# A change to a kernel

A Trainium2 kernel in raw Bass. Each change is traced through the code before it is run; then its result is given, and at the end why.

## The inputs

From the reference program:

~~~python
kernel_name = 'mk_audio_tower_d1_tok_aud1d256_r4_f6013a'
~~~

The reference program's inputs, by name, type and shape:

~~~text
x: float32 [16, 4000]
L0_attn_Wq: float32 [64, 512]
L0_attn_Wk: float32 [64, 512]
L0_attn_Wv: float32 [64, 512]
L0_attn_Wo: float32 [512, 64]
L0_ffn_sW1: float32 [64, 64]
L0_ffn_sb1: float32 [64]
L0_ffn_sW2: float32 [64, 128]
L0_ffn_sb2: float32 [128]
L0_ffn_sW3: float32 [128, 64]
L0_ffn_sb3: float32 [64]
L0_ffn_eW1: float32 [4, 64, 128]
L0_ffn_eb1: float32 [4, 128]
L0_ffn_eW2: float32 [4, 128, 64]
L0_ffn_eb2: float32 [4, 64]
L0_ffn_eW3: float32 [4, 64, 64]
L0_ffn_eb3: float32 [4, 64]
L0_ffn_gW: float32 [64, 4]
L0_ffn_gb: float32 [4]
~~~

## The kernel

This version passes the check below. Parts that the changes do not touch are left out, as marked.

~~~python
from contextlib import ExitStack
import numpy as np
import concourse.bass as bass
from concourse import mybir
ALU = mybir.AluOpType
ACT = mybir.ActivationFunctionType
F32 = mybir.dt.float32
F16 = mybir.dt.float16
I32 = mybir.dt.int32
AX_X = mybir.AxisListType.X
NB, NS = 16, 4000
UP, WIN = 4, 64
HOP = WIN // UP
NW = (UP * (NS - 1) + 1 - WIN) // WIN + 1
P = (NW + 1) // 2
TAP = 2 * HOP + 3
TAPS = 36
NBIN = WIN // 2 + 1
F, H, E = WIN, 8, 4
R = F // 2
NG = NB // 2
TB = 2 * P
TG = 2 * TB
# ... lines 24 to 31 stand in the diff
    for name, n in sizes:
# ... lines 33 to 39 stand in the diff
                   ("b1", E + 1), ("b2", 3), ("gb", E), ("b3", 2 * F)])
NV = 4 * E + 2
KV = 72
def constants():
    a = -0.75
    cf = np.zeros((128, NCF), np.float32)
    for c in range(2):
        for i in range(HOP):
            for j in range(UP):
                for k in range(4):
# ... lines 50 to 58 stand in the diff
            cf[c * WIN + n, at + NBIN + k - 1] = 0.5 * np.sin(2 * np.pi * n * k / WIN)
    for r in range(4):
        at = CF["fold4"][0] + r * R
        for k in range(R):
            cf[k, at + k] += 1
            cf[R, at + k] -= 2 if k else 1
            if k:
                cf[F - k, at + k] += 1
    for c in range(2):
        for v in range(2, 4):
            cf[c * NV + v * E:c * NV + v * E + E, CF["minus_low"][0]] = -1
        cf[c * NV + 4 * E + 1, CF["minus_low"][0]] = -1
    ch = np.zeros((128, NCH), np.float16)
    ch[:, slice(*CH["ident"])] = np.eye(128)
    for pair in range(2):
        for c in range(2):
            for v in range(2):
                for e in range(2):
                    at = CH["spread"][0] + (2 * pair + c) * 128 + e * F
                    ch[c * NV + v * E + 2 * pair + e, at:at + F] = 1
    return cf, ch
def build(nc, x, cf_in, ch_in, wa_in, wf_in, out, y_dram):
    with ExitStack() as ctx:
        def sb(name, shape, dt=F32):
            return ctx.enter_context(nc.sbuf_tensor(name, shape, dt))
        def sem(name):
            return ctx.enter_context(nc.semaphore(name))
        cf = sb("cf", [128, NCF])
        ch = sb("ch", [128, NCH], F16)
        wa = sb("wa", [F, NWA])
        wf = sb("wf", [128, NWF])
        area = sb("area", [128, 3 * NB * P + 2 * NB * F])
        tapsT = area[:, 0:NB * P]
        poly = area[:, NB * P:2 * NB * P]
        gauss = area[:, 2 * NB * P:3 * NB * P]
        spec2 = area[0:P, 3 * NB * P:].rearrange("p (t f) -> p t f", f=F)
        H1 = area[:, 0:2 * (E + 1) * TG].rearrange("p (s e n) -> p s e n", s=2, e=E + 1)
        H2 = area[:, 2 * (E + 1) * TG:2 * (E + 4) * TG].rearrange("p (s k n) -> p s k n", s=2, k=3)
        square7 = sb("square7", [128, NB * P])
        mag = sb("mag", [P, NB * 2, NBIN + 1])
        masked = sb("masked", [P, NB * 2, NBIN])
        dist = sb("dist", [P, NB * 2, NBIN])
        tok = sb("tok", [P, NB * 2, F])
        norm = sb("norm", [P, 8, NB * 2])
        xn = sb("xn", [P, NB * 2, R])
# ... lines 104 to 110 stand in the diff
        scoreW = sb("scoreW", [128, H, 2, R], F16)
        scoreP = sb("scoreP", [128, 2, 4, R], F16)
        outW = sb("outW", [128, 2, F])
        XT = sb("XT", [128, 3, TG], F16)
        YP = sb("YP", [128, 2, 2, 2, TG], F16)
        YS = sb("YS", [128, 3, H, TG], F16)
        probs = sb("probs", [P, 3, 4, TB])
        ZS = sb("ZS", [128, 2, 2, TG])
        h2 = sb("h2", [P, NB * 2, F])
# ... lines 120 to 124 left out
        X2T = sb("X2T", [128, NG, TG], F16)
# ... lines 126 to 130 left out
        gt = sb("gt", [P, 5, NB, E])
        gs = sb("gs", [P, 8, NB])
        w16 = sb("w16", [P, NB, KV], F16)
        WT = sb("WT", [KV, NB, P], F16)
        H2r = sb("H2r", [128, 2, 2, TG])
        res = sb("res", [P, 2, 2, 2, F])
        ps = ctx.enter_context(nc.psum_tensor("ps", [128, 8, 512], F32))
        def half_bank(n, rows, tiles):
            return ps[0:rows, n, :].bitcast(F16)[:, 0:tiles * 128].rearrange("p (t n) -> p t n", t=tiles)
        ident16 = ch[:, slice(*CH["ident"])]
        interp_in, const_in, const16_in, attn_w_in, ffn_w_in = (
# ... lines 142 to 149 stand in the diff
                             "wout_mm", "wout_cp"))
        xn_pool = sem("xn_pool")
        xs0_done, xs_pool, half_set, square_done, rstd_done = (
            sem(s) for s in ("xs0_done", "xs_pool", "half_set", "square_done", "rstd_done"))
        xt_mm, xt_cp, y_mm, y_hi, y_lo = (sem(s) for s in ("xt_mm", "xt_cp", "y_mm", "y_hi", "y_lo"))
        y_out = [[sem(f"y_out{i}_{k}") for k in range(2)] for i in range(2)]
        y_in = [[sem(f"y_in{i}_{k}") for k in range(2)] for i in range(3)]
        yd_mm, yd_hi, yd_lo = (sem(s) for s in ("yd_mm", "yd_hi", "yd_lo"))
        s_mm, s_act, z_mm, z_cp = (sem(s) for s in ("s_mm", "s_act", "z_mm", "z_cp"))
        ao_mm, h2_done = (sem(s) for s in ("ao_mm", "h2_done"))
        mirrored, packed = sem("mirrored"), sem("packed")
        ln_dve, ln_pool, x2s_done, x2t_mm, x2t_cp = (sem(s) for s in ("ln_dve", "ln_pool", "x2s_done", "x2t_mm", "x2t_cp"))
        w1_split, gate_mm, gate_dve, gate_act, b3_hi = (
            sem(s) for s in ("w1_split", "gate_mm", "gate_dve", "gate_act", "b3_hi"))
        route_done, wt_mm, wt_cp = (sem(s) for s in ("route_done", "wt_mm", "wt_cp"))
        l1_mm, l1_act, l1_dve, l2_mm, l2_act = (sem(s) for s in ("l1_mm", "l1_act", "l1_dve", "l2_mm", "l2_act"))
        wb_mm, mix_done, l3_mm, res_done = (
            sem(s) for s in ("wb_mm", "mix_done", "l3_mm", "res_done"))
        out_done = [sem("out_done0"), sem("out_done1")]
# ... lines 169 to 174 stand in the diff
        def stage_read(eng, g, k):
            eng.wait_ge(y_in[g % 3][k], 64 * ((g - 1) // 3 + 1))
# ... lines 177 to 187 stand in the diff
                    stage_read(sp, g - 3, k)
                sp.wait_ge(y_lo, 2 * g + k - 1)
                sp.dma_start(y_dram[g % 3][:, :, k, :], YP[:, g % 2, :, k, :]).then_inc(y_out[g % 2][k], 16)
            def read_back(g, k):
                sp.wait_ge(y_out[g % 2][k], 16 * ((g + 1) // 2))
                if g >= 3:
                    sp.wait_ge(s_mm, 8 * (g - 3) + 4 * (k + 1))
                stage = y_dram[g % 3]
                for hl in range(2):
                    for copy in range(2):
                        row = 64 * hl + R * copy
                        src = bass.AP(stage.tensor, stage.offset + (2 * hl + k) * TG,
                                      [[4 * TG, R], [R * 4 * TG, 4], [1, TG]])
                        sp.dma_start(YS[row:row + R, g % 3, 4 * k:4 * k + 4, :], src).then_inc(y_in[g % 3][k], 16)
# ... lines 202 to 206 left out
            for g in range(NG):
                sp.wait_ge(res_done, g + 1)
                sp.dma_start(out[2 * g:2 * g + 2, 0:NW - 1, :].rearrange("b (p c) f -> p b (c f)", c=2),
                             res[0:P - 1, g % 2].rearrange("p b c f -> p b (c f)")).then_inc(out_done[g % 2], 16)
                sp.dma_start(out[2 * g:2 * g + 2, NW - 1, :].rearrange("(a b) f -> a b f", a=1),
                             res[P - 1:P, g % 2, :, 0, :]).then_inc(out_done[g % 2], 16)
            for k in range(2):
                sp.wait_ge(out_done[k], 32 * (NG // 2))
        @block.tensor
        def _(pe):
            mm = nc.tensor.matmul
            def keep_warm(count):
                for _ in range(count):
# ... lines 220 to 256 stand in the diff
                       wqT[k0:k0 + F, h // 2, :], wkT[k0:k0 + F, h // 2, :].unsqueeze(1).broadcast_to([F, 2, R]),
                       start=True, stop=True)
            t.then_inc(wprod_mm, 1)
            keep_warm(6)
            pe.wait_ge(wv_cp, 1)
            for h in range(H):
                at = R * (h % 4)
                t = mm(ps[at:at + R, 2, (h // 4) * F:(h // 4 + 1) * F], wvT[:, h, :],
                       wa[:, WA["o"][0] + h * F:WA["o"][0] + (h + 1) * F], start=True, stop=True)
            t.then_inc(wout_mm, 1)
            keep_warm(6)
            def x_transpose(g):
                if g == 0:
                    pe.wait_ge(xs0_done, 1)
                    pe.wait_ge(const16_in, 16)
# ... lines 272 to 281 left out
                xt = half_bank(7 if g else 1, 128, 4)
                for i in range(4):
                    for c in range(4):
                        t = nc.tensor.transpose(xt[R * c:R * c + R, i, 0:P], xs[:, 4 * g + i, R * (c % 2):R * (c % 2) + R],
                                                ident16[0:P, 0:P])
                t.then_inc(xt_mm, 1)
            def y_project(g, k):
# ... lines 289 to 307 stand in the diff
                (bb, half), cj = unit_of[t // 2], t % 2
                if g >= 1 and cj == 0 and bb == 0:
                    stage_read(pe, g, half)
                if n >= 2:
                    pe.wait_ge(s_act, n - 1)
                if g == 0:
# ... lines 314 to 320 stand in the diff
                                          XT[F * j:F * j + F, 0, key:key + P],
                                          YS[F * j:F * j + F, 0, 2 * pair + hl, bb * TB:(bb + 1) * TB],
                                          start=(hl == 0), stop=(hl == 1))
                    last.then_inc(s_mm, 1)
                    return
                for j in range(2):
                    for c in range(4):
                        k0, k1 = R * c, min(R * c + R, P)
                        last = mm(ps[k0:k1, 2 * (n % 2) + j, 0:TG].rearrange("p (h n) -> p h n", h=2),
                                  XT[:, g % 3, (2 * bb + cj) * P + k0:(2 * bb + cj) * P + k1],
                                  YS[:, g % 3, 4 * half + 2 * j:4 * half + 2 * j + 2, bb * TB:(bb + 1) * TB],
                                  start=True, stop=True)
                last.then_inc(s_mm, 1)
            def mix(n):
                g, t = divmod(n, 8)
                u, cj = t // 2, t % 2
                bb, half = unit_of[u]
                keys = P - cj
                pe.wait_ge(s_act, n + 1)
                if cj == 0 and 4 * g + u >= 2:
                    pe.wait_ge(z_cp, 4 * g + u - 1)
# ... lines 342 to 348 stand in the diff
                              start=(cj == 0), stop=(cj == 1))
                last.then_inc(z_mm, 1)
            def attn_out(g):
                pe.wait_ge(z_cp, 4 * g + 4)
                for t in range(4):
                    for half in range(2):
                        for c in range(4):
                            q0, q1 = R * c, min(R * c + R, P)
                            last = mm(ps[q0:q1, 7, t * F:(t + 1) * F], ZS[:, g % 2, half, t * P + q0:t * P + q1],
                                      outW[:, half, :], start=(half == 0), stop=(half == 1))
                last.then_inc(ao_mm, 1)
            def x2_transpose(g):
# ... lines 361 to 365 left out
                for i in range(4):
                    for c in range(4):
                        last = nc.tensor.transpose(xt[R * c:R * c + R, i, 0:P], x2s[:, g % 2, i, R * c:R * c + R],
                                                   ident16[0:P, 0:P])
                last.then_inc(x2t_mm, 1)
            def gates(r):
                bank = 6 + r
# ... lines 373 to 376 left out
                for i in range(NB):
                    row = NB * r + i
                    last = mm(ps[0:P, bank, 2 * i * E:2 * (i + 1) * E],
                              X2T[:, row // 4, (row % 4) * P:(row % 4 + 1) * P],
                              wg[:].rearrange("p k e -> p (k e)"), start=True, stop=True)
                last.then_inc(gate_mm, 1)
            def routing_T(r):
                pe.wait_ge(route_done, r + 1)
                pe.wait_ge(w16_set, 1)
                wt = half_bank(6 + r, KV, 8)
                for b in range(8):
# ... lines 388 to 403 stand in the diff
                    y_project(2, n - 7)
                if t == (3 if g == 1 else 1) and 1 <= g < NG - 2:
                    x_transpose(g + 2)
                if t == (4 if g == 1 else 2) and 1 <= g < NG - 2:
                    y_project(g + 2, 0)
                if t == (5 if g == 1 else 4) and 1 <= g < NG - 2:
                    y_project(g + 2, 1)
# ... lines 411 to 422 left out
            def layer1(g, e):
# ... lines 424 to 430 left out
                for k, w in enumerate((w1h, w1l)):
                    for c in range(2):
                        if e < E:
                            last = mm(ps[F * c:F * c + F, n % 3, 0:TG], w[:, e * 128 + F * c:e * 128 + F * c + F],
                                      X2T[:, g, :], start=(k == 0), stop=(k == 1))
                        else:
                            last = mm(ps[F * c:F * c + F, n % 3, 0:TB].rearrange("p (b n) -> p b n", b=2),
# ... lines 438 to 441 left out
            def layer2(g, k):
                if g >= 1 and k == 0:
                    pe.wait_ge(l2_act, 3 * g)
                if k < 2:
# ... lines 446 to 448 left out
                    for j in range(2):
                        e = 2 * k + j
                        last = mm(ps[F * j:F * j + F, 3 + k, 0:TG],
                                  wf[:, WF["w2"][0] + e * F:WF["w2"][0] + (e + 1) * F], H1[:, g % 2, e, :],
                                  start=True, stop=True)
                else:
                    pe.wait_ge(l2_act, 3 * g + 2)
                    pe.wait_ge(l1_dve, 2 * g + 2)
                    for m in range(2):
                        for c in range(2):
                            at = WF["w2s"][0] + F * m
                            last = mm(ps[F * m:F * m + F, 3 + c, 0:TB], wf[F * c:F * c + F, at:at + F],
                                      H1[F * c:F * c + F, g % 2, E, 0:TB], start=True, stop=True)
                last.then_inc(l2_mm, 1)
            def spread(g, k):
# ... lines 464 to 468 left out
                for c in range(2):
                    for e in range(2):
                        at = CH["spread"][0] + (2 * k + c) * 128 + F * e
                        o = ps[F * e:F * e + F, 5, 0:TG].rearrange("p (b c n) -> p b c n", b=2, c=2)[:, :, c, :]
                        last = mm(o, ch[0:KV, at:at + F], WT[:, 2 * g:2 * g + 2, :], start=True, stop=True)
                last.then_inc(wb_mm, 1)
            def layer3(g):
# ... lines 476 to 479 left out
                for t in range(4):
                    b, c = divmod(t, 2)
                    for q0, q1 in ((0, F), (F, P)):
                        mm(ps[q0:q1, OUT_BANK[g], t * F:(t + 1) * F], WT[:, 2 * g + b, q0:q1], b3s[:, c * F:(c + 1) * F],
                           start=True, stop=False)
                    for k in range(3):
                        for q0, q1 in ((0, F), (F, P)):
                            last = mm(ps[q0:q1, OUT_BANK[g], t * F:(t + 1) * F],
# ... lines 488 to 533 left out
        def parts(rows):
            return xs[:, rows, 0:R], xs[:, rows, R:2 * R], xn[:, rows, :]
        dve1_at = {}
        gate_at = {}
        class Steps:
            def __init__(self, eng, s):
                self.eng, self.s, self.n = eng, s, 0
            def done(self, ins):
                ins.then_inc(self.s, 1)
                self.n += 1
                return self.n
            def wait(self, n=None):
                self.eng.wait_ge(self.s, self.n if n is None else n)
# ... lines 547 to 563 stand in the diff
            def peaks(rows):
                return mag[:, rows, NBIN:NBIN + 1].broadcast_to([P, rows.stop - rows.start, NBIN])
            def power(rows, q):
                dve.wait_ge(sq_done, q)
                dve1_at["power", rows.start] = st.done(
                    v.tensor_tensor(spec2[:, rows, 1:NBIN - 1], spec2[:, rows, 1:NBIN - 1],
                                    spec2[:, rows, NBIN:F], ALU.add))
            def over(rows):
                dve1_at["over", rows.start] = st.done(
                    v.scalar_tensor_tensor(masked[:, rows, :], peaks(rows), -ALPHA, mag[:, rows, 0:NBIN],
                                           ALU.mult, ALU.add))
            def distance(rows):
                st.wait(st.done(v.tensor_tensor(masked[:, rows, :], masked[:, rows, :], mag[:, rows, 0:NBIN], ALU.mult)))
                dve1_at["dist", rows.start] = st.done(
                    v.scalar_tensor_tensor(dist[:, rows, :], peaks(rows), -BETA, masked[:, rows, :],
                                           ALU.mult, ALU.add))
            power(first, 1)
            st.wait()
            dve1_at["peak"] = st.done(
                v.tensor_reduce(spec2[:, first, NBIN], spec2[:, first, 0:NBIN], AX_X, ALU.max))
            power(second, 2)
            power(rest, 4)
# ... lines 586 to 592 stand in the diff
            dve.wait_ge(act1, 3)
            distance(first)
            dve.wait_ge(act1, 4)
            distance(others)
            def soft_minimum(rows):
                st.wait()
                dve1_at["token", rows.start] = st.done(
                    v.tensor_tensor(tok[:, rows, 0:NBIN], masked[:, rows, :], dist[:, rows, :], ALU.subtract))
            def total(rows, of):
                st.wait()
                st.done(v.tensor_tensor(norm[:, 1, rows], of[:, rows, 0], of[:, rows, R], ALU.add))
                st.wait(st.done(v.tensor_reduce(norm[:, 0, rows], of[:, rows, 0:NBIN], AX_X, ALU.add)))
                st.done(v.scalar_tensor_tensor(norm[:, 2, rows], norm[:, 0, rows], 2.0, norm[:, 1, rows],
                                               ALU.mult, ALU.subtract))
            def centre(rows):
                st.wait()
                dve1_at["centred", rows.start] = st.done(
                    v.scalar_tensor_tensor(mag[:, rows, 0:NBIN], wide(2, rows, NBIN, norm), -1.0 / F,
                                           tok[:, rows, 0:NBIN], ALU.mult, ALU.add))
# ... lines 612 to 614 left out
            def variance(rows):
                st.wait()
                dve1_at["variance", rows.start] = st.done(
                    v.tensor_scalar(norm[:, 3, rows], norm[:, 2, rows], 1.0 / F, EPS, ALU.mult, ALU.add))
# ... lines 619 to 626 left out
            low = scoreW[F:128].rearrange("p (i s) r f -> p i (s r f)", i=2)
# ... lines 628 to 631 left out
            rows = slice(0, 4)
            dve.wait_ge(rstd_done, 1)
            st.wait(st.done(v.tensor_tensor(xn[:, rows, :], mag[:, rows, 0:R], wide(4, rows, R, norm), ALU.mult)))
# ... lines 635 to 637 left out
            def x_take(g):
                dve.wait_ge(xt_mm, g + 1)
                if g >= 3:
                    dve.wait_ge(s_mm, 8 * (g - 2))
                v.tensor_copy(XT[:, g % 3, :].rearrange("p (t n) -> p t n", t=4),
                              half_bank(7 if g else 1, 128, 4)[:, :, 0:P]).then_inc(xt_cp, 1)
            def y_take(g, k):
# ... lines 645 to 648 left out
                if g >= 2:
                    v.tensor_copy(YP[:, g % 2, 0, k, :], ps[:, y_bank(g, k), 0:TG]).then_inc(y_hi, 1)
                dve.wait_ge(y_hi, m + 1)
                v.tensor_tensor(YP[:, g % 2, 1, k, :], ps[:, y_bank(g, k), 0:TG], YP[:, g % 2, 0, k, :],
                                ALU.subtract).then_inc(y_lo, 1)
            def z_take(g, u):
                bb, half = unit_of[u]
# ... lines 656 to 658 left out
                v.tensor_copy(ZS[:, g % 2, half, bb * TB:(bb + 1) * TB],
                              ps[:, 4 + bb, half * TB:(half + 1) * TB]).then_inc(z_cp, 1)
            def add_attention(g):
                rows = slice(4 * g, 4 * g + 4)
                dve.wait_ge(ao_mm, g + 1)
                dve.wait_ge(mirrored, 2)
                v.scalar_tensor_tensor(h2[:, rows, :], ps[0:P, 7, 0:4 * F].rearrange("p (t f) -> p t f", f=F), 0.0,
                                       tok[:, rows, :], ALU.max, ALU.add).then_inc(h2_done, 1)
            def centre2(g):
                rows = slice(4 * g, 4 * g + 4)
                dve.wait_ge(h2_done, g + 1)
                v.tensor_reduce(lnst[:, 0, :], h2[:, rows, :], AX_X, ALU.add).then_inc(ln_dve, 1)
# ... lines 671 to 673 left out
                v.scalar_tensor_tensor(ln[:], lnst[:, 0, :].unsqueeze(2).broadcast_to([P, 4, F]), -1.0 / F,
                                       h2[:, rows, :], ALU.mult, ALU.add).then_inc(ln_dve, 1)
            def squares2(g):
                dve.wait_ge(ln_pool, 5 * g + 1)
                v.tensor_reduce(lnst[:, 2, :], lnsq[:], AX_X, ALU.add).then_inc(ln_dve, 1)
# ... lines 679 to 685 left out
            def per_token(row):
                return gs[:, row].unsqueeze(2).broadcast_to([P, NB, E])
            def gate_logits(r):
# ... lines 689 to 691 left out
                gb = wf[0:P, slice(*WF["gb"])].unsqueeze(1).broadcast_to([P, NB, E])
                step(v.tensor_reduce(gt[:, 0], ps[0:P, 6 + r, 0:2 * NB * E].rearrange("p (t k e) -> p t e k", k=2, e=E),
                                     AX_X, ALU.add))
                step(v.tensor_tensor(gt[:, 0], gt[:, 0], gb, ALU.add))
# ... lines 696 to 698 left out
            def gate_softmax(r):
# ... lines 700 to 702 left out
                gst.done(v.tensor_reduce(gs[:, 1], gt[:, 1], AX_X, ALU.add))
# ... lines 704 to 707 left out
            def count_wins(d):
                gst.wait()
                gst.done(v.tensor_tensor(gt[:, 0, :, 0:E - d], gt[:, 0, :, 0:E - d], gt[:, 1 + d, :, 0:E - d], ALU.add))
# ... lines 711 to 722 left out
            def gate_gap(r):
# ... lines 724 to 728 left out
                gst.done(v.tensor_reduce(gs[:, 4], gt[:, 4], AX_X, ALU.add))
                gate_at["gap", r] = gst.n
            def gate_rows(r):
# ... lines 732 to 734 left out
                step(v.tensor_tensor(gt[:, 0], gt[:, 2], gt[:, 3], ALU.add))
                wv = w16[:, 8 * r:8 * r + 8, 0:2 * NV].rearrange("p b (c v) -> p b c v", c=2)
                weight = gt[:, 0].rearrange("p (b c) e -> p b c e", c=2)
                for k in (0, 2 * E):
                    gst.done(v.tensor_copy(wv[:, :, :, k:k + E], weight))
                step(v.memset(wv[:, :, :, 4 * E:NV], 1.0))
                gst.done(v.tensor_tensor(wv[:, :, :, E:2 * E], weight, wv[:, :, :, 0:E], ALU.subtract))
                v.tensor_tensor(wv[:, :, :, 3 * E:4 * E], weight, wv[:, :, :, 0:E], ALU.subtract).then_inc(route_done, 1)
# ... lines 743 to 760 stand in the diff
            variance(third)
            y_take(1, 1)
            z_take(0, 0)
            soft_minimum(later)
            total(later, tok)
            z_take(0, 1)
            centre(later)
            x_take(2)
# ... lines 769 to 776 left out
            x_take(3)
# ... lines 778 to 783 left out
            for g in range(2, NG):
                z_take(g - 1, 3)
                if g + 2 < NG:
                    x_take(g + 2)
# ... lines 788 to 813 left out
            def relu1(g, e):
# ... lines 815 to 818 left out
                wide1 = TG if e < E else TB
                v.tensor_scalar(H1[:, g % 2, e, 0:wide1], ps[:, n % 3, 0:wide1],
                                wf[:, WF["b1"][0] + e:WF["b1"][0] + e + 1],
                                0.0, ALU.add, ALU.max).then_inc(l1_dve, 1)
            def weigh(g, k):
# ... lines 824 to 827 left out
                v.tensor_tensor(H2[:, g % 2, k, :], H2r[:, g % 2, k, :], ps[:, 5, 0:TG], ALU.mult).then_inc(mix_done, 1)
            def finish(g):
# ... lines 830 to 832 left out
                v.tensor_tensor(res[:, g % 2].rearrange("p b c f -> p (b c) f"),
                                ps[0:P, OUT_BANK[g], 0:4 * F].rearrange("p (t f) -> p t f", f=F),
                                h2[:, 4 * g:4 * g + 4, :], ALU.add).then_inc(res_done, 1)
# ... lines 836 to 868 left out
                    relu1(g + 1, 4)
                if g == 2:
                    gate_wins_far(1)
                if g == 3:
                    routing_take(1)
        @block.scalar
        def _(act):
# ... lines 876 to 899 stand in the diff
            fn(mag[:, others, 0:NBIN], spec2[:, others, 0:NBIN], ACT.Sqrt).then_inc(act1, 1)
            def mask(rows):
                act.wait_ge(dve1, dve1_at["over", rows.start])
                fn(masked[:, rows, :], masked[:, rows, :], ACT.Sigmoid).then_inc(act1, 1)
            def distance_plus(rows):
                act.wait_ge(dve1, dve1_at["dist", rows.start])
# ... lines 906 to 912 stand in the diff
            act.wait_ge(vfold_mm, 1)
            fn(wvT[:].rearrange("p h n -> p (h n)"), ps[0:F, 3, 0:H * R], ACT.Copy).then_inc(wv_cp, 1)
# ... lines 915 to 931 stand in the diff
                fn(gt[:, 2], gt[:, 0], ACT.Sigmoid, scale=-1.0).then_inc(gate_act, 1)
            def gap_sigmoids(r):
                act.wait_ge(gate_dve, gate_at["gap", r])
                fn(gs[:, 5], gs[:, 4], ACT.Sigmoid).then_inc(gate_act, 1)
                fn(gs[:, 6], gs[:, 4], ACT.Sigmoid, scale=-1.0).then_inc(gate_act, 1)
            for n in range(8 * NG):
                act.wait_ge(s_mm, n + 1)
                if n >= 3:
# ... lines 940 to 947 stand in the diff
                if n == 8 * (NG - 2) + 4:
                    gate_sigmoids(0)
                if n == 8 * (NG - 1) + 7:
                    gap_sigmoids(0)
            def relu1(g, e):
                n = (E + 1) * g + e
                act.wait_ge(l1_mm, n + 1)
                if g >= 2:
                    act.wait_ge(l2_mm, 3 * (g - 1))
                fn(H1[:, g % 2, e, :], ps[:, n % 3, 0:TG], ACT.Relu,
                   bias=wf[:, WF["b1"][0] + e:WF["b1"][0] + e + 1]).then_inc(l1_act, 1)
            def relu2(g, k):
# ... lines 960 to 963 left out
                if k < 2:
                    dst, src = H2r[:, g % 2, k, :], ps[:, 3 + k, 0:TG]
                else:
                    dst = H2[:, g % 2, 2, :].rearrange("p (b c n) -> p c b n", b=2, c=2)
                    src = ps[:, 3:5, 0:TB].rearrange("p c (b n) -> p c b n", b=2)
                fn(dst, src, ACT.Relu,
                   bias=wf[:, WF["b2"][0] + k:WF["b2"][0] + k + 1]).then_inc(l2_act, 1)
# ... lines 971 to 976 left out
                        relu1(g + 1, k)
                    if g == 1 and k == 2:
                        gate_sigmoids(1)
                    if g == 3 and k == 1:
                        gap_sigmoids(1)
        @block.gpsimd
# ... lines 983 to 992 stand in the diff
                v.tensor_tensor(norm[:, 4, rows], norm[:, 3, rows], half_neg[0:P, rows],
                                ALU.pow).then_inc(rstd_done, 1)
            def split_rows(g):
                rows = slice(4 * g, 4 * g + 4)
                pool.wait_ge(rstd_done, min(g + 1, 5))
                v.tensor_tensor(xn[:, rows, :], mag[:, rows, 0:R],
                                norm[:, 4, rows].unsqueeze(2).broadcast_to([P, 4, R]), ALU.mult).then_inc(xn_pool, 1)
# ... lines 1000 to 1004 left out
            def norm2(g):
# ... lines 1006 to 1008 left out
                v.tensor_scalar(lnst[:, 3, :], lnst[:, 2, :], 1.0 / F, EPS, ALU.mult, ALU.add).then_inc(ln_pool, 1)
# ... lines 1010 to 1021 left out
            inverse_deviation(slice(0, 4), first)
            inverse_deviation(slice(4, 8), first)
            split_rows(1)
            pool.wait_ge(wprod_lo, 1)
            for k in range(2):
                v.tensor_copy(scoreP[:, k].rearrange("p (j i) r -> p i j r", i=2),
                              scoreW[:, :, 0, :].rearrange("p (i a j) r -> p i a j r", i=2, a=2)[:, :, k]).then_inc(packed, 1)
# ... lines 1029 to 1032 left out
            b3 = wf[0:KV, slice(*WF["b3"])]
            v.tensor_copy(b3h[:], b3).then_inc(b3_hi, 1)
            pool.wait_ge(b3_hi, 1)
            v.tensor_scalar(b3h[:], b3h[:], cf[0:KV, slice(*CF["minus_low"])], None, ALU.mult).then_inc(b3_hi, 1)
            pool.wait_ge(b3_hi, 2)
            v.tensor_tensor(b3s[:], b3h[:], b3, ALU.add).then_inc(w1_split, 1)
# ... lines 1039 to 1042 left out
            inverse_deviation(slice(8, 12), third)
            split_rows(2)
            inverse_deviation(slice(12, 16), third)
            split_rows(3)
            inverse_deviation(later, later)
            for rows in (slice(0, 16), later):
# ... lines 1049 to 1057 left out
def kernel(**inputs):
# ... lines 1059 to 1063 left out
    wo = a["L0_attn_Wo"].reshape(F, H * F)
    by_head = [a["L0_attn_W" + c].reshape(F, F, H).transpose(0, 2, 1).reshape(F, H * F) for c in "qkv"]
    wa = np.concatenate([*by_head, wo], axis=1)
    wf = np.zeros((128, NWF), f32)
    def put(name, at, rows, block):
        c0 = WF[name][0] + at
        wf[rows:rows + block.shape[0], c0:c0 + block.shape[1]] = block
    for half in range(2):
        for e in range(E):
            put("w1", e * 128, half * F, ffn["eW1"][e])
        put("w1", E * 128, half * F, ffn["sW1"])
        put("gate", 0, half * F, ffn["gW"])
# ... lines 1076 to 1083 left out
    for c in range(2):
        put("b1", E, c * F, ffn["sb1"][:, None])
    put("b2", 2, 0, ffn["sb2"][:, None])
    put("gb", 0, 0, np.broadcast_to(ffn["gb"][None, :], (128, E)))
    last_bias = stacked((ffn["eb3"], 4), (ffn["sb3"][None, :], 2))
    for c in range(2):
        put("b3", c * F, c * NV, last_bias)
# ... lines 1091 to 1096 stand in the diff
              "wa_in": np.ascontiguousarray(wa), "wf_in": wf}
    nc = bacc.Bacc("TRN2", target_bir_lowering=False, num_devices=1)
    aps = [nc.dram_tensor(n, v.shape, mybir.dt.from_np(v.dtype), kind="ExternalInput").ap() for n, v in arrays.items()]
    out = nc.dram_tensor("tower_out", (NB, NW, F), F32, kind="ExternalOutput").ap()
    y_stage = [nc.dram_tensor(f"y_stage{i}", (128, 2, 2, TG), F16, kind="Internal").ap() for i in range(3)]
    build(nc, *aps, out, y_stage)
    r = run_bass_kernel_spmd(nc, [arrays], core_ids=[0])
    return r.results[0]["tower_out"]
~~~

## The check

Each version is built for the chip and then run in the instruction-level simulator with its race detector on. The run must end, and the outputs must be finite and agree with the reference within bounds. A version can fail by a data race, a semaphore race, a deadlock, NaN or inf, wrong values, a read of memory that it has not written, or a refusal by the build. The simulator fills memory that was never written with NaN and refuses most reads of bytes that still belong to an earlier tile. The race detector takes semaphore waits and drains, with what follows from them, as order. Queue order serves between TensorE's matmuls and transposes, except in the row-tile case below; on another engine it does not order a compute instruction's write after an earlier compute instruction's read, whatever the distance. It also counts as data races, when nothing orders them, two engines on one PSUM bank and 32-partition quadrant, reads included; two matmuls from different row tiles of one tiling mode into one bank and quadrant; and two Pool instructions in which different Q7 cores both read or both write the same 16 partitions, the cores being counted from each operand's start partition. A wait on an engine's compute instruction covers its earlier compute instructions. Most reads of SBUF or PSUM bytes last written under another tensor's name are refused, padding included.

## Change 1, to the kernel above

~~~diff
--- before.py
+++ after.py
@@ -24,8 +24,9 @@
 QSCALE = 64.0
 SCORE_SCALE = float(F) ** 0.5 / QSCALE
 ALPHA, BETA = 0.12, 0.9
-PAIR_BANK = (2, 3, 4, 5)
+PARTS = ((0, 0, 2), (1, 0, 3), (0, 1, 4), (1, 1, 5), (2, None, 6), (3, None, 5))
 EPS = 1e-5
+OFFSET = 0.3
 OUT_BANK = (NG - 1) * (6,) + (7,)
 def columns(sizes):
     at, out = 0, {}
@@ -33,7 +34,7 @@
         out[name] = (at, at + n)
         at += n
     return out, at
-CF, NCF = columns([("interp", 128), ("dft", 128), ("fold4", 128), ("minus_low", 1)])
+CF, NCF = columns([("interp", 128), ("dft", F), ("fold4", 128), ("minus_low", 1)])
 CH, NCH = columns([("ident", 128), ("spread", 4 * 128)])
 WA, NWA = columns([("q", H * F), ("k", H * F), ("v", H * F), ("o", H * F)])
 WF, NWF = columns([("w1", E * 128 + F), ("gate", E), ("w2", E * F), ("w2s", 128), ("w3", 3 * F),
@@ -50,9 +51,10 @@
                     t = abs(j / UP - (k - 1))
                     w = ((a + 2) * t - (a + 3)) * t * t + 1 if t <= 1 else ((a * t - 5 * a) * t + 8 * a) * t - 4 * a
                     cf[c * HOP + i + k, CF["interp"][0] + c * WIN + UP * i + j] += w
+    cf[TAP, slice(*CF["interp"])] = OFFSET
     n = np.arange(WIN)
     for c in range(2):
-        at = CF["dft"][0] + c * WIN
+        at = CF["dft"][0]
         for k in range(NBIN):
             cf[c * WIN + n, at + k] = 0.5 * np.cos(2 * np.pi * n * k / WIN)
         for k in range(1, NBIN - 1):
@@ -104,7 +106,7 @@
         xs = sb("xs", [P, NB * 2, 2 * R], F16)
         half_neg = sb("half_neg", [128, 2 * NB])
         warm = sb("warm", [128, 128], F16)
-        idle = sb("idle", [1, 3])
+        idle = sb("idle", [1, 2])
         wqT = sb("wqT", [128, H // 2, 128])
         wkT = sb("wkT", [128, H // 2, R])
         wvT = sb("wvT", [F, H, R])
@@ -142,8 +144,8 @@
             sem(s) for s in ("interp_in", "const_in", "const16_in", "attn_w_in", "ffn_w_in"))
         taps_in = [sem(f"taps_in{q}") for q in range(2)]
         w16_set = sem("w16_set")
-        warm_set, idle_set, pad_set, pad_pool, interp_mm, gsq_done, gauss_done, poly_done, sum_done = (
-            sem(s) for s in ("warm_set", "idle_set", "pad_set", "pad_pool", "interp_mm", "gsq_done", "gauss_done", "poly_done", "sum_done"))
+        warm_set, idle_set, pad_set, pad_pool, interp_mm, gsq_done, gauss_done, poly_done, sum_done, sum_pool = (
+            sem(s) for s in ("warm_set", "idle_set", "pad_set", "pad_pool", "interp_mm", "gsq_done", "gauss_done", "poly_done", "sum_done", "sum_pool"))
         dft_mm, sq_done, act1, dve1 = (sem(s) for s in ("dft_mm", "sq_done", "act1", "dve1"))
         wfold_mm, vfold_mm, wq_cp, wk_cp, wv_cp, wprod_mm, wprod_hi, wprod_lo, wout_mm, wout_cp = (
             sem(s) for s in ("wfold_mm", "vfold_mm", "wq_cp", "wk_cp", "wv_cp", "wprod_mm", "wprod_hi", "wprod_lo",
@@ -169,6 +171,8 @@
         block = ctx.enter_context(nc.Block())
         first, others, third, later = slice(0, 8), slice(8, 2 * NB), slice(8, 16), slice(16, 2 * NB)
         second, rest = slice(8, 16), slice(16, 2 * NB)
+        def columns_of(b):
+            return slice(0, TG) if b is None else slice(b * TB, (b + 1) * TB)
         unit_of = [(bb, half) for half in range(2) for bb in range(2)]
         def y_bank(g, k):
             return 7 if k == 1 and g in (1, 2) else 6
@@ -177,11 +181,12 @@
         @block.sync
         def _(sp):
             for i, cols in enumerate((slice(0, 4 * P), slice(4 * P, NB * P))):
-                sp.wait_ge(pad_set, i + 1)
                 if i:
+                    sp.wait_ge(pad_set, 1)
                     sp.wait_ge(pad_pool, 1)
                 sp.dma_start(tapsT[0:TAPS, cols], x[:, cols]).then_inc(taps_in[i], 16)
             sp.dma_start(wa[:], wa_in).then_inc(attn_w_in, 16)
+            sp.dma_start(ch[:], ch_in).then_inc(const16_in, 16)
             sp.dma_start(wf[:], wf_in).then_inc(ffn_w_in, 16)
             def send(g, k):
                 if g >= 4:
@@ -220,37 +225,47 @@
                     mm(ps[:, 0, :].rearrange("p (a n) -> p a n", a=4), warm[:],
                        warm[:].unsqueeze(1).broadcast_to([128, 4, 128]), start=True, stop=True)
             pe.wait_ge(warm_set, 1)
-            keep_warm(8)
+            keep_warm(6)
             pe.wait_ge(interp_in, 16)
             for q in range(4):
                 if q < 2:
                     pe.wait_ge(taps_in[q], 16)
-                mm(ps[:, 4 + q, 0:4 * P], cf[:, slice(*CF["interp"])], tapsT[:, 4 * q * P:4 * (q + 1) * P],
+                rows = TAPS if q == 0 else 128
+                mm(ps[:, 4 + q, 0:4 * P], cf[0:rows, slice(*CF["interp"])], tapsT[0:rows, 4 * q * P:4 * (q + 1) * P],
                    start=True, stop=True).then_inc(interp_mm, 1)
             pe.wait_ge(const_in, 16)
             for q in range(4):
-                pe.wait_ge(sum_done, q + 1)
+                if q < 3:
+                    pe.wait_ge(sum_pool, q + 1)
+                else:
+                    pe.wait_ge(sum_done, 1)
+                if q >= 2:
+                    pe.wait_ge(poly_done, 2 * q - 2)
                 for i in range(4):
                     b = 4 * q + i
-                    t = mm(ps[0:P, q, i * 128:(i + 1) * 128], poly[:, b * P:(b + 1) * P], cf[:, slice(*CF["dft"])],
-                           start=True, stop=True)
+                    for c in range(2):
+                        k0 = WIN * c
+                        t = mm(ps[0:P, 2 * q + c, i * F:(i + 1) * F], poly[k0:k0 + WIN, b * P:(b + 1) * P],
+                               cf[k0:k0 + WIN, slice(*CF["dft"])], start=True, stop=True)
                 t.then_inc(dft_mm, 1)
             pe.wait_ge(attn_w_in, 16)
             fold4 = cf[0:F, slice(*CF["fold4"])]
+            pe.wait_ge(sq_done, 1)
             for p in range(H // 2):
-                mm(ps[:, 4, p * 128:(p + 1) * 128], wa[:, WA["q"][0] + p * 128:WA["q"][0] + (p + 1) * 128], fold4,
+                mm(ps[:, 0, p * 128:(p + 1) * 128], wa[:, WA["q"][0] + p * 128:WA["q"][0] + (p + 1) * 128], fold4,
                    start=True, stop=True)
             for p in range(H // 2):
-                t = mm(ps[:, 5, p * R:(p + 1) * R], wa[:, WA["k"][0] + p * 128:WA["k"][0] + (p + 1) * 128],
+                t = mm(ps[:, 1, p * R:(p + 1) * R], wa[:, WA["k"][0] + p * 128:WA["k"][0] + (p + 1) * 128],
                        fold4[:, 0:R], start=True, stop=True)
             t.then_inc(wfold_mm, 1)
-            pe.wait_ge(sq_done, 4)
+            pe.wait_ge(sq_done, 2)
             for h in range(H):
                 t = mm(ps[0:F, 3, h * R:(h + 1) * R], wa[:, WA["v"][0] + h * F:WA["v"][0] + (h + 1) * F],
                        fold4[:, 0:R], start=True, stop=True)
             t.then_inc(vfold_mm, 1)
             pe.wait_ge(wq_cp, 1)
             pe.wait_ge(wk_cp, 1)
+            pe.wait_ge(sq_done, 4)
             for h in range(H):
                 k0 = F * (h % 2)
                 t = mm(ps[:, 6 + h % 2, (h // 2) * F:(h // 2 + 1) * F].rearrange("p (r f) -> p r f", r=2),
@@ -289,19 +304,24 @@
                 pe.wait_ge(xt_cp, g + 1)
                 if g == 1:
                     pe.wait_ge(packed, 2)
+                    pe.wait_ge(yd_lo, 5)
                 else:
                     pe.wait_ge(y_lo, 2 if g == 2 else 2 * g + k - 2)
                 for i in range(4):
                     last = mm(ps[R * i:R * i + R, y_bank(g, k), 0:TG], scoreP[:, k, i, :], XT[:, g % 3, :],
                               start=True, stop=True)
                 last.then_inc(y_mm, 1)
-            def y_pair(p):
-                if p == 0:
+            def y_part(i):
+                p, b, bank = PARTS[i]
+                cols = columns_of(b)
+                if i == 0:
                     pe.wait_ge(xt_cp, 1)
                     pe.wait_ge(wprod_lo, 1)
                     pe.wait_ge(wout_cp, 1)
+                if i == 5:
+                    pe.wait_ge(yd_lo, 4)
                 slot = 4 * (p % 2) + 2 * (p // 2)
-                mm(ps[:, PAIR_BANK[p], 0:TG], scoreW[:, slot:slot + 2].rearrange("p h r f -> p (h r f)"), XT[:, 0, :],
+                mm(ps[:, bank, cols], scoreW[:, slot:slot + 2].rearrange("p h r f -> p (h r f)"), XT[:, 0, cols],
                    start=True, stop=True).then_inc(yd_mm, 1)
             def scores(n):
                 g, t = divmod(n, 8)
@@ -314,7 +334,7 @@
                     key = (2 * bb + cj) * P
                     for i in range(2):
                         pair = 2 * half + i
-                        pe.wait_ge(yd_lo, pair + 1)
+                        pe.wait_ge(yd_lo, (5 if half else 3 if bb else 1) + i)
                         for hl in range(2):
                             for j in range(2):
                                 last = mm(ps[0:P, 2 * (n % 2) + j, i * TB:(i + 1) * TB],
@@ -342,7 +362,7 @@
                 if n == 0:
                     pe.wait_ge(yd_lo, 3)
                 if n == 2:
-                    pe.wait_ge(yd_lo, 4)
+                    pe.wait_ge(yd_lo, 6)
                 for hh in range(4):
                     last = mm(ps[R * hh:R * hh + R, 4 + bb, half * TB:(half + 1) * TB],
                               xn[0:keys, 4 * g + 2 * bb + cj, :], probs[0:keys, n % 3, hh, :],
@@ -388,16 +408,19 @@
                     last = nc.tensor.transpose(wt[:, b, 0:P], w16[:, 8 * r + b, :], ident16[0:P, 0:P])
                 last.then_inc(wt_mm, 1)
             x_transpose(0)
-            for p in range(4):
-                y_pair(p)
+            for i in range(5):
+                y_part(i)
             x_transpose(1)
             for n in range(8 * NG):
                 g, t = divmod(n, 8)
                 scores(n)
                 if n >= 2:
                     mix(n - 2)
-                if n in (0, 1):
-                    y_project(1, n)
+                if n == 0:
+                    y_part(5)
+                if n == 1:
+                    y_project(1, 0)
+                    y_project(1, 1)
                 if n == 6:
                     x_transpose(2)
                 if n in (7, 8):
@@ -547,17 +570,15 @@
         @block.vector
         def _(dve):
             v = nc.vector
-            for cols in (slice(0, 4 * P), slice(4 * P, 8 * P)):
-                v.memset(tapsT[:, cols], 0.0).then_inc(pad_set, 1)
+            v.memset(tapsT[:, 4 * P:10 * P], 0.0).then_inc(pad_set, 1)
             for q in range(4):
                 cols = slice(4 * q * P, 4 * (q + 1) * P)
                 dve.wait_ge(gsq_done, q + 1)
                 v.scalar_tensor_tensor(poly[:, cols], ps[:, 4 + q, 0:4 * P], 4.0, square7[:, cols],
                                        ALU.mult, ALU.add).then_inc(poly_done, 1)
-                dve.wait_ge(poly_done, q + 1)
-                dve.wait_ge(gauss_done, q + 1)
-                v.scalar_tensor_tensor(poly[:, cols], poly[:, cols], 1.2, gauss[:, cols],
-                                       ALU.add, ALU.add).then_inc(sum_done, 1)
+            dve.wait_ge(poly_done, 4)
+            dve.wait_ge(gauss_done, 4)
+            v.tensor_tensor(poly[:, 12 * P:], poly[:, 12 * P:], gauss[:, 12 * P:], ALU.add).then_inc(sum_done, 1)
             st = Steps(dve, dve1)
             def wide(row, rows, n, of):
                 return of[:, row, rows].unsqueeze(2).broadcast_to([P, rows.stop - rows.start, n])
@@ -586,7 +607,7 @@
             dve.wait_ge(act1, 1)
             over(first)
             dve.wait_ge(wfold_mm, 1)
-            v.tensor_copy(wqT[:].rearrange("p a n -> p (a n)"), ps[:, 4, :]).then_inc(wq_cp, 1)
+            v.tensor_copy(wqT[:].rearrange("p a n -> p (a n)"), ps[:, 0, :]).then_inc(wq_cp, 1)
             dve.wait_ge(act1, 2)
             st.wait(st.done(v.tensor_reduce(mag[:, others, NBIN], mag[:, others, 0:NBIN], AX_X, ALU.max)))
             over(others)
@@ -743,18 +764,20 @@
             def routing_take(r):
                 dve.wait_ge(wt_mm, r + 1)
                 v.tensor_copy(WT[:, 8 * r:8 * r + 8, :], half_bank(6 + r, KV, 8)[:, :, 0:P]).then_inc(wt_cp, 1)
-            def pair_low(p):
-                dve.wait_ge(yd_hi, p + 1)
-                v.tensor_tensor(YS[:, 0, 2 * p + 1, :], ps[:, PAIR_BANK[p], 0:TG], YS[:, 0, 2 * p, :],
+            def part_low(i):
+                p, b, bank = PARTS[i]
+                cols = columns_of(b)
+                dve.wait_ge(yd_hi, i + 1)
+                v.tensor_tensor(YS[:, 0, 2 * p + 1, cols], ps[:, bank, cols], YS[:, 0, 2 * p, cols],
                                 ALU.subtract).then_inc(yd_lo, 1)
             x_take(0)
             total(third, tok)
+            for i in range(4):
+                part_low(i)
+            x_take(1)
+            part_low(4)
             centre(third)
-            pair_low(0)
-            pair_low(1)
-            x_take(1)
-            pair_low(2)
-            pair_low(3)
+            part_low(5)
             square(third)
             y_take(1, 0)
             total(third, masked)
@@ -876,24 +899,20 @@
             n_interp = CF["interp"][1]
             act.dma_start(cf[:, 0:n_interp], cf_in[:, 0:n_interp]).then_inc(interp_in, 16)
             act.dma_start(cf[:, n_interp:], cf_in[:, n_interp:]).then_inc(const_in, 16)
-            act.dma_start(ch[:], ch_in).then_inc(const16_in, 16)
             fn = nc.scalar.activation
             for q in range(4):
                 cols = slice(4 * q * P, 4 * (q + 1) * P)
                 act.wait_ge(interp_mm, q + 1)
-                fn(square7[:, cols], ps[:, 4 + q, 0:4 * P], ACT.Square, bias=-0.7).then_inc(gsq_done, 1)
+                fn(square7[:, cols], ps[:, 4 + q, 0:4 * P], ACT.Square, bias=-0.7 - OFFSET).then_inc(gsq_done, 1)
                 act.wait_ge(gsq_done, q + 1)
                 fn(gauss[:, cols], square7[:, cols], ACT.Exp, scale=-0.5).then_inc(gauss_done, 1)
             def spectrum_square(q):
                 act.wait_ge(dft_mm, q + 1)
-                fn(spec2[:, 8 * q:8 * q + 8, :], ps[0:P, q, :].rearrange("p (t f) -> p t f", f=F),
+                fn(spec2[:, 8 * q:8 * q + 8, :].rearrange("p (b c) f -> p b c f", c=2),
+                   ps[0:P, 2 * q:2 * q + 2, 0:4 * F].rearrange("p c (b f) -> p b c f", f=F),
                    ACT.Square).then_inc(sq_done, 1)
-            spectrum_square(0)
-            spectrum_square(1)
-            act.wait_ge(idle_set, 1)
-            fn(idle[:, 1:2], idle[:, 0:1], ACT.Sqrt)
-            spectrum_square(2)
-            spectrum_square(3)
+            for q in range(4):
+                spectrum_square(q)
             act.wait_ge(dve1, dve1_at["peak"])
             fn(mag[:, first, :], spec2[:, first, 0:NBIN + 1], ACT.Sqrt).then_inc(act1, 1)
             act.wait_ge(dve1, dve1_at["power", rest.start])
@@ -906,7 +925,7 @@
                 fn(dist[:, rows, :], dist[:, rows, :], ACT.Softplus).then_inc(act1, 1)
             mask(first)
             act.wait_ge(wfold_mm, 1)
-            fn(wkT[:].rearrange("p a n -> p (a n)"), ps[:, 5, 0:H // 2 * R], ACT.Copy).then_inc(wk_cp, 1)
+            fn(wkT[:].rearrange("p a n -> p (a n)"), ps[:, 1, 0:H // 2 * R], ACT.Copy).then_inc(wk_cp, 1)
             mask(others)
             distance_plus(first)
             distance_plus(others)
@@ -915,17 +934,20 @@
             act.wait_ge(wprod_mm, 1)
             fn(scoreW[:].rearrange("p (i s) r f -> p i (s r f)", i=2), ps[:, 6:8, 0:4 * F],
                ACT.Copy, scale=QSCALE).then_inc(wprod_hi, 1)
-            fn(idle[:, 2:3], idle[:, 0:1], ACT.Sigmoid)
+            act.wait_ge(idle_set, 1)
+            fn(idle[:, 1:2], idle[:, 0:1], ACT.Sigmoid)
             act.wait_ge(wout_mm, 1)
             fn(outW[:].rearrange("p a f -> p (a f)"), ps[:, 2, 0:2 * F], ACT.Copy).then_inc(wout_cp, 1)
             def second_high(k):
                 act.wait_ge(y_mm, k + 1)
                 fn(YP[:, 1, 0, k, :], ps[:, y_bank(1, k), 0:TG], ACT.Copy).then_inc(y_hi, 1)
-            def pair_high(p):
-                act.wait_ge(yd_mm, p + 1)
-                fn(YS[:, 0, 2 * p, :], ps[:, PAIR_BANK[p], 0:TG], ACT.Copy).then_inc(yd_hi, 1)
-            for p in range(4):
-                pair_high(p)
+            def part_high(i):
+                p, b, bank = PARTS[i]
+                cols = columns_of(b)
+                act.wait_ge(yd_mm, i + 1)
+                fn(YS[:, 0, 2 * p, cols], ps[:, bank, cols], ACT.Copy).then_inc(yd_hi, 1)
+            for i in range(5):
+                part_high(i)
             def gate_sigmoids(r):
                 act.wait_ge(gate_dve, gate_at["logits", r])
                 fn(gt[:, 1], gt[:, 0], ACT.Sigmoid).then_inc(gate_act, 1)
@@ -940,8 +962,10 @@
                     act.wait_ge(z_mm, n - 2)
                 fn(probs[:, n % 3].rearrange("p (j h) n -> p j (h n)", j=2), ps[0:P, 2 * (n % 2):2 * (n % 2) + 2, 0:TG],
                    ACT.Sigmoid, scale=SCORE_SCALE).then_inc(s_act, 1)
-                if n in (0, 1):
-                    second_high(n)
+                if n == 0:
+                    part_high(5)
+                if n in (1, 2):
+                    second_high(n - 1)
                 if n == 6:
                     act.wait_ge(dve1, dve1_at["centred", later.start])
                     fn(masked[:, later, :], mag[:, later, 0:NBIN], ACT.Square).then_inc(square_done, 1)
@@ -983,10 +1007,15 @@
         def _(pool):
             v = nc.gpsimd
             v.memset(warm[:], 0.0).then_inc(warm_set, 1)
-            v.memset(tapsT[:, 8 * P:NB * P], 0.0).then_inc(pad_pool, 1)
+            v.memset(tapsT[:, 10 * P:NB * P], 0.0).then_inc(pad_pool, 1)
             v.memset(half_neg[:], -0.5).then_inc(half_set, 1)
             v.memset(idle[:], 0.0).then_inc(idle_set, 1)
             v.memset(w16[:, :, 2 * NV:KV], 0.0).then_inc(w16_set, 1)
+            for q in range(3):
+                cols = slice(4 * q * P, 4 * (q + 1) * P)
+                pool.wait_ge(poly_done, q + 1)
+                pool.wait_ge(gauss_done, q + 1)
+                v.tensor_tensor(poly[:, cols], poly[:, cols], gauss[:, cols], ALU.add).then_inc(sum_pool, 1)
             pool.wait_ge(half_set, 1)
             def inverse_deviation(rows, of):
                 pool.wait_ge(dve1, dve1_at["variance", of.start])
@@ -1091,6 +1120,7 @@
     cf, ch = constants()
     padded = np.pad(a["x"], ((0, 0), (1, 2 * HOP)), mode="edge")
     taps = np.zeros((TAPS, NB, P), f32)
+    taps[TAP] = 1.0
     for s in range(TAP):
         taps[s] = padded[:, s:s + 2 * HOP * P:2 * HOP]
     arrays = {"x_in": taps.reshape(TAPS, NB * P), "cf_in": cf, "ch_in": ch,
~~~

### Trace

1. Hunks in diff order.
 - `PARTS` replaces `PAIR_BANK` (banks 2,3,4,5,6,5); `OFFSET`; "dft" narrows to F columns.
 - `cf[TAP, interp] = OFFSET`, and the dft rows of both halves share one column range.
 - `idle` [1,2]; new semaphore `sum_pool`; `columns_of`.
 - SP: the first taps DMA has no wait, and `ch` moves here from ACT.
 - PE: interp q=0 uses 36 rows; dft is split by half into banks 2q+c; folds go to banks 0 and 1; waits on `sq_done`.
 - `y_project` waits `yd_lo` 5; `y_part`; scores and mix wait counts; PE loop order.
 - DVE: memset 4P:10P, poly and one sum; `wqT` source; `part_low` order.
 - ACT: bias, `spectrum_square`, `wkT` source, idle Sigmoid, `part_high`, `second_high` at n=1,2.
 - Pool: memset 10P:, three sums. Host: `taps[TAP] = 1.0`.

2. Constants. NW=249, P=125, TB=250, TG=500, TAP=35, TAPS=36. The highest interp row is c*HOP+i+k = 16+15+3 = 34, so row 35 is free. `for s in range(TAP)` fills rows 0..34, so row 35 stays 1.0. The interpolation becomes u+0.3. Square with bias -1.0 gives (u-0.7)^2. `4.0` times the bank gives 4u+1.2, which replaces the dropped 1.2. Values agree.

3. Does interp read unwritten taps? q=0 reads rows 0:36 of columns 0:4P, exactly what DMA 0 writes; `taps_in[0]` is awaited. q=1..3 read 128 rows of 4P:16P. The DVE memset covers 4P:10P and Pool's covers 10P:16P; DMA 1 waits `pad_set` 1 and `pad_pool` 1, and PE waits `taps_in[1]`. The unwritten rows 36+ of columns 0:500 are later H1[:,0,0], which `relu1` writes in full first. Closed.

4. Poly and sums. DVE writes poly q after `gsq_done` q+1, so ACT and DVE never share bank 4+q at once. Pool waits `poly_done` q+1 and `gauss_done` q+1, then updates columns of q in SBUF; all operands start at partition 0, so the Q7 cores keep their own partitions. DVE waits both at 4 before columns 12P onward. PE q=0..2 waits `sum_pool` q+1; q=3 waits `sum_done` 1. Every written poly block has its sum before the matmul.

5. Does dft overwrite interp banks still being read? q=2 writes banks 4,5 after `poly_done` 2; q=3 writes 6,7 after `poly_done` 4. Each poly instruction follows the Square of its bank, so both readers are done. Banks 0..3 hold only earlier warm matmuls, from the same engine.

6. Row tiles. c=0 uses rows 0:64 into bank 2q, c=1 rows 64:128 into bank 2q+1, so neighbouring matmuls of different row tiles have different banks. The fold of k uses row tile 0 in bank 1, where dft used row tile 64: `pe.wait_ge(sq_done, 1)` comes after ACT read the finished q=0, which orders them. Bank 3 has the same shape, closed by `sq_done` 2. The products use bank 6+h%2 with k0=F*(h%2), matching dft q=3, after `sq_done` 4. Several `start=True` matmuls in one bank clear only bits, as the Trainium skill says of PSUM, and none accumulates across them.

7. Spectrum layout. Output i*64 in bank 2q+c maps through "p c (b f) -> p b c f" to tile 8q+2b+c; the former 128-column output gave the same order. All 256 columns in both banks are written.

8. Copies. `wqT` reads bank 0, 512 columns, all written by four 128-column folds; `wkT` reads bank 1, columns 0:128. `keep_warm` after the products writes bank 0 after `wq_cp`. `x_transpose(0)` writes bank 1, and PE has waited `wk_cp`. Bank 0 and bank 1 are clear of readers.

9. `y_part` bank reuse. Bank 2: `wout_cp`. Bank 3: `wv_cp`, awaited before the out products. Banks 4,5: last read by spectrum q=2, covered by `sq_done` 4. Bank 6: products, covered by `wprod_lo`; the subtraction that raises it is left out, but `x_transpose(1)` in bank 7 relied on the same pair. Part 5 in bank 5 waits `yd_lo` 4, meaning part 3's high and low reads are finished.

10. Score counts. Half 0, bb 0 waits 1,2: parts 0,1 (pairs 0,1, block 0). bb 1 waits 3,4: parts 2,3. Half 1 waits 5,6: parts 4,5. `scores(1)` writes banks 2 and 3 at i=0 after waiting only 1; is part 1's read in bank 3 open? `scores(0)` had already waited 2 on this queue. Closed. `mix(0)` writes bank 4 after 3 (part 2 done); `mix(2)` writes bank 5 after 6 (part 5 done).

11. Order for deadlock. PE: parts 0..4, `x_transpose(1)`, `scores(0)`, `y_part(5)`, `scores(1)`, two projections. ACT: highs 0..4, Sigmoid 0, high 5, Sigmoid 1, `second_high(0)`, Sigmoid 2, `second_high(1)`. DVE: lows 0..3, `x_take(1)`, low 4, centre, low 5, square, `y_take(1, 0)`.
 `y_part(5)` needs low 3, which needs high 3: earlier on both. Low 5 needs high 5, which needs Sigmoid 0 and `y_part(5)`; `scores(0)` needs only lows 0,1. `x_take(1)` needs `x_transpose(1)`, whose rows 4..7 come from the `first` group on Pool, not from `centre(third)`; its printed Pool work needs `variance` of `first` only, though some of its waits are left out.
 `second_high(1)` at n=2 needs `y_mm` 2, issued at PE n=1. ACT n=3 needs `z_mm` 1 from `mix(0)` at PE n=2. No cycle appears.

12. Projections of g=1. Bank 6 held part 4, read until `yd_lo` 5, which is awaited. Bank 7 held `x_transpose(1)`, read by `x_take(1)`, covered by `xt_cp` 2. `second_high(0)` reads bank 6 while PE writes bank 7: different banks. `y_take(1, 1)` still follows both highs, and `y_project(2, ...)` waits `y_lo` 2.

13. Buffer reuse. Pool's reads of gauss and poly precede the H1 writes through `sum_pool`, dft, `sq_done`. `read_back(3, k)` over YS slot 0 waits the scores of that half, which follow the parts. XT slot 0 is rewritten after `s_mm` 8, behind all parts.

14. Small items. `ch` still raises `const16_in` by 16 once. The idle Sigmoid waits `idle_set` 1, and both its columns are memset. `dve1` counts keep their order, since part instructions increment other semaphores. SBUF use shrinks.

15. Weighing. No fault was found. The riskiest new access is part 5's reuse of bank 5 between part 3 and `mix(2)`; it is closed by `pe.wait_ge(yd_lo, 4)` before and `pe.wait_ge(yd_lo, 6)` after. Residual doubt lies in left-out waits of `x_transpose` and `y_take`. The forecast is a pass.

Verdict before the run: it passes the check (chance of passing: 84 in 100).

### Result

The version passed the check. It also gave the right result on a Trainium2 chip.

## Why change 1 passed

A near version failed with a data race:

~~~text
PsumBankConflict: PSUM bank conflict (core 0): DVE READ(ps) and the earlier Activation READ(ps) both use PSUM bank 2, partitions 0-31, and nothing orders them: the earlier instruction is Activation instruction #28 and engine DVE is only synchronized with Activation instructions through #26.
Prior Instruction I-3334 : ACT Activation wait:S[yd_mm]>=1 out=[dt.float16@YS_set+250:[[12000, 128], [1, 250]]] in=[dt.float32@ps_set+1274:[[4096, 128], [1, 250]], 0, 1, 0] func=ActivationFunctionType.Copy  update:S[yd_hi]++1
[cut]
~~~

From that version to this one (the hunks that bear on the fault; 7 others are left out):

~~~diff
--- before.py
+++ after.py
@@ -25,5 +25,5 @@
 SCORE_SCALE = float(F) ** 0.5 / QSCALE
 ALPHA, BETA = 0.12, 0.9
-PAIR_BANK = (2, 3, 4, 5)
+PARTS = ((0, 0, 2), (1, 0, 3), (0, 1, 4), (1, 1, 5), (2, None, 6), (3, None, 5))
 EPS = 1e-5
 OFFSET = 0.3
@@ -310,11 +312,15 @@
                               start=True, stop=True)
                 last.then_inc(y_mm, 1)
-            def y_pair(p):
-                if p == 0:
+            def y_part(i):
+                p, b, bank = PARTS[i]
+                cols = columns_of(b)
+                if i == 0:
                     pe.wait_ge(xt_cp, 1)
                     pe.wait_ge(wprod_lo, 1)
                     pe.wait_ge(wout_cp, 1)
+                if i == 5:
+                    pe.wait_ge(yd_lo, 4)
                 slot = 4 * (p % 2) + 2 * (p // 2)
-                mm(ps[:, PAIR_BANK[p], 0:TG], scoreW[:, slot:slot + 2].rearrange("p h r f -> p (h r f)"), XT[:, 0, :],
+                mm(ps[:, bank, cols], scoreW[:, slot:slot + 2].rearrange("p h r f -> p (h r f)"), XT[:, 0, cols],
                    start=True, stop=True).then_inc(yd_mm, 1)
             def scores(n):
@@ -757,18 +765,18 @@
                 dve.wait_ge(wt_mm, r + 1)
                 v.tensor_copy(WT[:, 8 * r:8 * r + 8, :], half_bank(6 + r, KV, 8)[:, :, 0:P]).then_inc(wt_cp, 1)
-            def pair_low(i, p, cols):
+            def part_low(i):
+                p, b, bank = PARTS[i]
+                cols = columns_of(b)
                 dve.wait_ge(yd_hi, i + 1)
-                v.tensor_tensor(YS[:, 0, 2 * p + 1, cols], ps[:, PAIR_BANK[p], cols], YS[:, 0, 2 * p, cols],
+                v.tensor_tensor(YS[:, 0, 2 * p + 1, cols], ps[:, bank, cols], YS[:, 0, 2 * p, cols],
                                 ALU.subtract).then_inc(yd_lo, 1)
             x_take(0)
             total(third, tok)
-            pair_low(0, 0, batch0)
-            pair_low(1, 1, batch0)
-            pair_low(2, 0, batch1)
-            pair_low(3, 1, batch1)
+            for i in range(4):
+                part_low(i)
             x_take(1)
-            pair_low(4, 2, both)
+            part_low(4)
             centre(third)
-            pair_low(5, 3, both)
+            part_low(5)
             square(third)
             y_take(1, 0)
@@ -934,11 +942,11 @@
                 act.wait_ge(y_mm, k + 1)
                 fn(YP[:, 1, 0, k, :], ps[:, y_bank(1, k), 0:TG], ACT.Copy).then_inc(y_hi, 1)
-            def pair_high(p, cols):
-                act.wait_ge(yd_mm, p + 1)
-                fn(YS[:, 0, 2 * p, cols], ps[:, PAIR_BANK[p], cols], ACT.Copy).then_inc(yd_hi, 1)
-            for cols in (batch0, batch1):
-                for p in range(2):
-                    pair_high(p, cols)
-            pair_high(2, both)
+            def part_high(i):
+                p, b, bank = PARTS[i]
+                cols = columns_of(b)
+                act.wait_ge(yd_mm, i + 1)
+                fn(YS[:, 0, 2 * p, cols], ps[:, bank, cols], ACT.Copy).then_inc(yd_hi, 1)
+            for i in range(5):
+                part_high(i)
             def gate_sigmoids(r):
                 act.wait_ge(gate_dve, gate_at["logits", r])
~~~

The easiest place to break was the overlap of ACT's `part_high` with DVE's `part_low`. After part 0's increment of `yd_hi`, DVE may read that part's bank while ACT goes on to parts 1 and 2. `PARTS` puts parts 0 to 3 in banks 2, 3, 4 and 5, so both column halves of a pair never share a bank. Part 4 uses bank 6. Part 5 returns to bank 5, and `pe.wait_ge(yd_lo, 4)` places its matmul, and so its later high read, after DVE's read of part 3.

The near version cut only the columns: both halves of pair 0 stayed in `PAIR_BANK[0]`, bank 2. Its ACT order was batch0 of pairs 0 and 1, then batch1 of pair 0. The printed read `ps_set+1274` is 2*512+250, the batch1 read. DVE is synchronized only through #26, and the conflict is with #28, two instructions later; the DVE partner is likely `pair_low(0, 0, batch0)`, since the message does not name that instruction.

The message states the rule that decides it, and the Trainium skill's PSUM page agrees: two engines on one bank and quadrant collide, reads included, even at disjoint columns. The kernel before the change read each pair whole in its own bank, with the low read behind its `yd_hi`.

The trace in hindsight. The forecast was right. Steps 9 and 10 decided it, by following bank reuse through `yd_lo`. They do not ask whether a high read of a later part can meet a low read of an earlier one in one bank; only the part 3 and part 5 case is closed.

Step 5 is false in "Banks 0..3 hold only earlier warm matmuls": `keep_warm` writes `ps[:, 0, :]`, bank 0 alone. The conclusion stands.

Step 9 on bank 6, step 11 on `x_transpose(1)` and step 12 on `y_take(1, 1)` rested on left-out lines. The pass settles those doubts for the simulator, and the run on a chip gave the right result.

To carry over. When a PSUM read by two engines is cut into column parts so they overlap sooner, check that parts in flight together lie in different banks; disjoint columns of one bank and quadrant still conflict, reads included.
